# A change to a kernel

A Trainium2 kernel in Tile. Each change is traced through the code before it is run; then its result is given, and at the end why.

## The inputs

From the reference program:

~~~python
kernel_name = 'mk_decoder_postln_d2_seqx_r4_07ccd0'
~~~

The reference program's inputs, by name, type and shape:

~~~text
x: float32 [16, 128, 256]
ctx_1024: float32 [16, 128, 256]
mask_Bx1x1xS2_if1: int32 [16, 1, 1, 128]
L0_attn_c_attn_w: float32 [768, 256]
L0_attn_c_attn_b: float32 [768]
L0_attn_q2l_w: float32 [32, 16]
L0_attn_q2l_b: float32 [32]
L0_attn_kv2l_w: float32 [32, 16]
L0_attn_kv2l_b: float32 [32]
L0_attn_l2o_w: float32 [16, 32]
L0_attn_l2o_b: float32 [16]
L0_attn_wqk_w: float32 [32, 32]
L0_attn_wqk_b: float32 [32]
L0_attn_cproj_w: float32 [256, 256]
L0_attn_cproj_b: float32 [256]
L0_xattn_Wq: float32 [256, 256]
L0_xattn_bq: float32 [256]
L0_xattn_Wk: float32 [256, 256]
L0_xattn_bk: float32 [256]
L0_xattn_Wv: float32 [256, 256]
L0_xattn_bv: float32 [256]
L0_xattn_ln_gamma: float32 [256]
L0_xattn_ln_beta: float32 [256]
L0_ffn_w_gate: float32 [704, 256]
L0_ffn_w_up: float32 [704, 256]
L0_ffn_w_down: float32 [256, 704]
L1_attn_w_attn: float32 [512, 256]
L1_attn_b_attn: float32 [512]
L1_attn_w_k2: float32 [256, 256]
L1_attn_b_k2: float32 [256]
L1_attn_w_proj: float32 [256, 256]
L1_attn_b_proj: float32 [256]
L1_xattn_Wq: float32 [256, 256]
L1_xattn_bq: float32 [256]
L1_xattn_Wk: float32 [256, 256]
L1_xattn_bk: float32 [256]
L1_xattn_Wv: float32 [256, 256]
L1_xattn_bv: float32 [256]
L1_xattn_Wo: float32 [256, 256]
L1_xattn_bo: float32 [256]
L1_xattn_W1: float32 [256, 1024]
L1_xattn_b1: float32 [1024]
L1_xattn_W2: float32 [1024, 256]
L1_xattn_b2: float32 [256]
L1_xattn_g1: float32 [256]
L1_xattn_be1: float32 [256]
L1_xattn_g2: float32 [256]
L1_xattn_be2: float32 [256]
L1_ffn_weight: float32 [256, 256]
L1_ffn_bias: float32 [256]
~~~

## The kernel

This version passes the check below. Parts that the changes do not touch are left out, as marked.

~~~python
from contextlib import ExitStack
import concourse.bass as bass
import concourse.tile as tile
from concourse import mybir
from concourse.masks import make_causal_mask, make_identity
from concourse._compat import with_exitstack
F32 = mybir.dt.float32
BF16 = mybir.dt.bfloat16
I32 = mybir.dt.int32
U32 = mybir.dt.uint32
AF = mybir.ActivationFunctionType
ALU = mybir.AluOpType
AX = mybir.AxisListType
B, T, D, H, HD, LAT = 16, 128, 256, 16, 16, 32
P = 128
NS = 4
W3 = 3 * 4
VW = HD + 1
FF = 704
NFC = 6
HID = 1024
EPS = 1e-5
COLS = [
# ... lines 24 to 26 left out
ROWS = [
# ... lines 28 to 30 left out
def _places(parts):
    at, out = 0, {}
    for name, n in parts:
        out[name] = slice(at, at + n)
        at += n
    return out, at
COL, NCOL = _places(COLS)
ROW, NROW = _places(ROWS)
ARRAYS = [
# ... lines 40 to 52 left out
    def __init__(self):
        self.free = dict(PE=0.0, V=0.0, S=0.0, GP=0.0, Q=0.0)
        self.wrote, self.read = {}, {}
        self.mode = None
        self.last = 0.0
    @staticmethod
    def key(ap):
        t = getattr(ap, "tensor", None)
        return getattr(t, "name", None) if t is not None else getattr(ap, "name", None)
    def run(self, eng, out, ins, cost, after=0.0):
        at = self.free[eng]
        k = self.key(out)
        for by, when in (self.wrote.get(k, (eng, 0.0)), self.read.get(k, (eng, 0.0))):
# ... lines 66 to 70 left out
        self.free[eng] = end
# ... lines 72 to 75 left out
    def done(self, ap):
        return max(t.get(self.key(ap), ("", 0.0))[1] for t in (self.wrote, self.read))
def _cols(ap):
    n = 1
    for s in ap.shape[1:]:
        n *= s
    return n
class Timed:
    def __init__(self, clock, name, engine):
        self._c, self._n, self._e = clock, name, engine
        self.engine = engine.engine
    def _cost(self, op, out, ins):
# ... lines 88 to 102 left out
        if self._n == "V":
# ... lines 104 to 106 left out
            ps = any("ps" in str(Clock.key(i)) for i in ins)
            return 0.16 + n / (1920.0 if one and not ps else 960.0), 0.0
        if op == "tensor_tensor":
            return (0.57 if n == 1 else 0.2 + n * 0.00205), 0.0
        return 0.2 + n * 0.0008, 0.0
    def __getattr__(self, op):
        f = getattr(self._e, op)
        def call(*args, **kw):
            aps = [v for v in list(args) + list(kw.values()) if hasattr(v, "dtype") and hasattr(v, "shape")]
            cost, after = self._cost(op, aps[0], aps[1:])
            self._c.run(self._n, aps[0], aps[1:], cost, after)
            return f(*args, **kw)
        return call
@with_exitstack
def decoder_kernel(ctx: ExitStack, tc: tile.TileContext, a: dict, out: bass.AP):
    nc = tc.nc
    clock = Clock()
    V, S, PE, GP = (
        Timed(clock, n, e) for n, e in (("V", nc.vector), ("S", nc.scalar), ("PE", nc.tensor), ("GP", nc.gpsimd))
    )
    const = ctx.enter_context(tc.tile_pool(name="const", bufs=1))
    own = ctx.enter_context(tc.tile_pool(name="own", bufs=1))
    wk = ctx.enter_context(tc.tile_pool(name="wk", bufs=2))
    sm = ctx.enter_context(tc.tile_pool(name="sm", bufs=4))
    ps_s = ctx.enter_context(tc.tile_pool(name="ps_s", bufs=4, space=bass.MemoryType.PSUM))
    ps_p = ctx.enter_context(tc.tile_pool(name="ps_p", bufs=4, space=bass.MemoryType.PSUM))
    w = {}
    def load(name, queue, shape=None, src=None):
        w[name] = const.tile(list(shape or a[name].shape), F32, tag=name, name=name)
        queue.dma_start(out=w[name], in_=a[name] if src is None else src)
    def load_heads(name, at=0, n=H, queue=nc.sync):
        key = f"{name}{at}" if at else name
        t = w[key] = const.tile([P, 2, n * HD + HD], F32, tag=key, name=key)
        GP.memset(t[:, :, n * HD :], 0.0)
        src = a[name][:, :, 32 * at : 32 * (at + n)].rearrange("p k (h d) -> p k h d", d=32)
        for kc in range(2):
            queue.dma_start(
                out=t[:, kc, : n * HD].rearrange("p (h d) -> p h d", d=HD), in_=src[:, kc, :, :HD]
            )
    incoming = {}
    def load_input(b):
        t = wk.tile([P, 2, P], F32, tag="xin", name=f"xT_in_{b}", bufs=2)
        nc.sync.dma_start(out=t, in_=a["xT"][:, :, b * T : (b + 1) * T])
        u = wk.tile([P, D], F32, tag="x0", name=f"x_in_{b}", bufs=2)
        nc.sync.dma_start(out=u, in_=a["x"][b])
        incoming[b] = (t, u)
    def raw(tag, shape, src, queue):
        t = own.tile(list(shape), F32, tag=tag, name=f"raw_{tag}")
        queue.dma_start(out=t, in_=src)
        return t
    load("w_qkv", nc.sync, (P, 2, 2 * D), a["w_qkv"][:, :, : 2 * D])
    load("cols", nc.scalar)
    load_input(0)
    raw_v = raw("A3", (P, 2, D), a["w_qkv"][:, :, 2 * D :], nc.scalar)
    raw_l2o = raw("B3", (P, 4 * VW), a["w_l2o"], nc.scalar)
    for name in ("w_kv2l", "w_q2l", "w_q2l_p", "w_kv2l_p"):
        load(name, nc.scalar)
    for name in ("cosT", "sinT", "w_wqk"):
        load(name, nc.sync)
    rows = const.tile([P, NROW], F32, tag="rows", name="rows")
    nc.gpsimd.dma_start(out=rows, in_=a["rows"].partition_broadcast(P))
    load("w_cproj", nc.sync)
    for name in ("w_x0q", "w_x0kv", "blk"):
        load(name, nc.sync)
    cols = w["cols"]
    def col(name, i=0):
        s = COL[name].start + i
        return cols[:, s : s + 1]
    def row(name):
        return rows[:, ROW[name]]
    ident = const.tile([P, P], F32, tag="ident", name="ident")
    make_identity(nc, ident)
    ident_b = const.tile([P, P], BF16, tag="ident_b", name="ident_b")
    GP.tensor_copy(ident_b, ident)
    causal, causal_t = (const.tile([P, P], BF16, tag=n, name=n) for n in ("causal", "causal_t"))
    cm = wk.tile([P, P], F32, tag="bd", name="cm", bufs=1)
    for m, sign in ((causal, 1), (causal_t, -1)):
        GP.memset(cm, 0.0)
        nc.gpsimd.affine_select(
            out=cm, in_=cm, compare_op=ALU.is_ge, fill=-1e30, base=0, pattern=[[-sign, P]], channel_multiplier=sign
        )
        GP.tensor_copy(m, cm)
    strict = const.tile([P, P], F32, tag="strict", name="strict")
    GP.memset(strict, 1.0)
    nc.gpsimd.affine_select(
        out=strict, in_=strict, compare_op=ALU.is_gt, fill=0.0, base=0, pattern=[[1, P]], channel_multiplier=-1
    )
    half = const.tile([P, 1], F32, tag="half", name="half")
    GP.memset(half, -0.5)
    pick = const.tile([P, 4], BF16, tag="pick", name="pick")
    GP.memset(pick, 0.0)
    for r in range(4):
        for i in range(3):
            nc.gpsimd.affine_select(
                out=pick, in_=pick, compare_op=ALU.not_equal, fill=1.0, base=-32 * r - 4 * i, pattern=[[-1, 4]],
                channel_multiplier=1,
            )
    maxima = [const.tile([P, 4, 32], BF16, tag=f"maxima{i}", name=f"maxima{i}") for i in range(2)]
    for t in maxima:
        GP.memset(t, 0.0)
    errors = [const.tile([P, 8, 4, HD], F32, tag=f"errors{i}", name=f"errors{i}") for i in range(2)]
    for t in errors:
        GP.memset(t, 0.0)
    ones3 = const.tile([P, P], BF16, tag="ones3", name="ones3")
    GP.memset(ones3, 1.0)
    terms = const.tile([P, 1], F32, tag="terms", name="terms")
    GP.memset(terms, 0.0)
    for r in range(4):
        for i, term in enumerate((-998244352.0, -1753088.0, -2560.0)):
            nc.gpsimd.affine_select(
                out=terms, in_=terms, compare_op=ALU.not_equal, fill=term, base=-32 * r - i, pattern=[[0, 1]],
                channel_multiplier=1,
            )
    turns = {}
    def turn(name, n):
        turns[name] = turns.get(name, -1) + 1
        return turns[name] % n
    rings = {}
    def ring(pool, tag, bufs, shape, dtype, name):
        t = pool.tile(shape, dtype, tag=tag, name=name, bufs=bufs)
        held = rings.setdefault(tag, [])
        if len(held) >= bufs:
            old = min(held, key=clock.done)
            held.remove(old)
            clock.read[Clock.key(t)] = ("", clock.done(old))
        held.append(t)
        return t
    def psum(pool, tag, shape, name, dtype=F32):
        t = ring(pool, tag, 4, [P, 512], F32, "ps_" + name)
        if dtype != F32:
            t = t.bitcast(dtype)
        n = 1
        for s in shape:
            n *= s
        v = t[:, :n]
        if len(shape) == 2:
            v = v.rearrange("p (a b) -> p a b", b=shape[1])
        elif len(shape) == 3:
            v = v.rearrange("p (a b c) -> p a b c", b=shape[1], c=shape[2])
        return v
    def bank(shape, name, dtype=F32):
        return psum(ps_p, "p", shape, name, dtype)
    def work(tag, bufs, shape, name, dtype=F32):
        return ring(wk, tag, bufs, shape, dtype, name)
    def mine(s, tag, shape, name, dtype=F32):
        return ring(own, f"{tag}{s}", 1, shape, dtype, name)
    def small(n, tag, name, bufs=4):
        return ring(sm, tag, bufs, [P, n], F32, name)
    def layernorm(dst, h, name):
        st = small(6, "bnst", f"st_{name}")
        V.bn_stats(st, h)
        mv = small(2, "bnmv", f"mv_{name}")
        V.bn_aggr(mv, st)
        ve = small(1, "ve", f"ve_{name}")
        V.tensor_scalar(ve, mv[:, 1:2], EPS, None, ALU.add)
        r = small(1, "rstd", f"rstd_{name}")
        GP.tensor_tensor(r, ve, half, ALU.pow)
        yield ("V",)
        V.tensor_scalar(dst, h, mv[:, 0:1], r, ALU.subtract, ALU.mult)
    def layernorm_affine(dst, h, g, be, name):
        yield from layernorm(dst, h, name)
        GP.tensor_tensor(dst, dst, row(g), ALU.mult)
        GP.tensor_tensor(dst, dst, row(be), ALU.add)
    xs = {}
    def new_x(b, s, name):
        k = turn(f"x{s}", 2)
        return mine(s, f"x{k}_", [P, D], f"x_{name}_{b}")
    def transposed(src, n_chunks, dst, name):
        for c0 in range(0, n_chunks, 4):
            n = min(4, n_chunks - c0)
            t = bank((n, P), f"tr_{name}_{c0}")
            for i in range(n):
                PE.transpose(t[:, i, :], src[:, (c0 + i) * P : (c0 + i + 1) * P], ident)
            S.copy(dst[:, c0 : c0 + n, :], t)
    def project_heads(p, weight, rhs):
        for c in range(4):
            for kc in range(2):
                for r in range(4):
                    at = (4 * c + r) * HD
                    PE.matmul(
                        p[32 * r : 32 * r + 32, c, :], lhsT=weight[:, kc, at : at + 32], rhs=rhs[:, kc, :],
                        start=(kc == 0), stop=(kc == 1),
                    )
    def project(p, stationary, rhs):
        for c in range(p.shape[1]):
            for kc in range(2):
                PE.matmul(p[:, c, :], lhsT=stationary(c, kc), rhs=rhs[:, kc, :], start=(kc == 0), stop=(kc == 1))
    def by_groups(ss, lhsT, rhs, start, stop):
        for c in range(4):
            for r in range(4):
                PE.matmul(ss[r][:, c, :], lhsT=lhsT(r, c), rhs=rhs(r, c), start=start, stop=stop and c == 3)
    def quad(name):
        return [psum(ps_s, "s", (4, P), f"{name}_{r}") for r in range(4)]
    def attention(b, s, q, k, kd, v, masked, name):
        def begin(ss, transposed_):
            if masked is None:
                for r in range(4):
                    PE.matmul(
                        ss[r], lhsT=ident_b, rhs=(causal_t if transposed_ else causal).unsqueeze(1).to_broadcast([P, 4, P]),
                        start=True, stop=False,
                    )
            else:
                for r in range(4):
                    m = masked[32 * r : 32 * r + 3, :]
                    o = ones3[32 * r : 32 * r + 3, :]
                    PE.matmul(
                        ss[r], lhsT=m if transposed_ else o,
                        rhs=(o if transposed_ else m).unsqueeze(1).to_broadcast([3, 4, P]), start=True, stop=False,
                    )
        yield "PE", "quad"
        ss = quad(f"s_{name}")
        begin(ss, False)
        rs = [slice(32 * r, 32 * r + kd) for r in range(4)]
        by_groups(ss, lambda r, c: q[rs[r], c, :], lambda r, c: k[rs[r], c, :], False, True)
        nm = small(16, "nm", f"nm_{name}")
        for r in range(4):
            V.tensor_reduce(nm[:, 4 * r : 4 * r + 4], ss[r], AX.X, ALU.max, negate=True)
        nm = nm.rearrange("p (r c) -> p r c", c=4)
        mx = maxima[turn("maxima", 2)]
        left = [small(16, "left", f"left{i}_{name}").rearrange("p (r c) -> p r c", c=4) for i in range(2)]
        V.tensor_copy(mx[:, :, 0:4], nm)
        V.tensor_tensor(left[0], nm, mx[:, :, 0:4], ALU.subtract)
# ... lines 329 to 331 left out
        t = bank((P,), f"tm_{name}", BF16)
        PE.transpose(t, mx.rearrange("p r c -> p (r c)"), ident_b)
        mT = work("mT", 2, [P, P], f"mT_{name}", BF16)
        V.tensor_copy(mT, t)
        yield "PE", "quad", "e"
        st = quad(f"st_{name}")
        begin(st, True)
        by_groups(st, lambda r, c: k[rs[r], c, :], lambda r, c: q[rs[r], c, :], False, False)
        w3 = [slice(32 * r, 32 * r + W3) for r in range(4)]
        by_groups(
            st, lambda r, c: pick[w3[r], c : c + 1].to_broadcast([W3, P]), lambda r, c: mT[w3[r], :], False, True
        )
        e = []
        for r in range(4):
            e.append(work("e", 8, [P, 4, P], f"e_{name}_{r}"))
            S.activation(e[r], st[r], AF.Exp)
        yield "PE", "p"
        yp = bank((4, P), f"yp_{name}")
        for c in range(4):
            for r in range(4):
                h = 4 * c + r
                PE.matmul(
                    yp[32 * r : 32 * r + 32, c, :], lhsT=v[:, h * VW : h * VW + 32], rhs=e[r][:, c, :],
                    start=True, stop=True,
                )
        release("e", e)
        ys = work("t2", 3, [P, 4, P], f"ys_{name}")
        S.copy(ys, yp)
        yield "PE", "p"
        t = bank((4, P), f"ty_{name}")
        for c in range(4):
            PE.transpose(t[:, c, :], ys[:, c, :], ident)
        t = t.rearrange("p c (r d) -> p c r d", d=32)
        ri = small(16, "ri", f"ri_{name}").rearrange("p (c r o) -> p c r o", c=4, r=4)
        V.reciprocal(ri, t[:, :, :, HD : HD + 1])
        y = mine(s, "y", [P, D], f"y_{name}")
        V.tensor_tensor(
            y.rearrange("p (c r d) -> p c r d", c=4, r=4), t[:, :, :, :HD], ri.to_broadcast([P, 4, 4, HD]), ALU.mult
        )
        return y
    def with_bias(b, s, name):
        t = mine(s, "z", [P, D], f"xb_{name}_{b}")
        GP.tensor_tensor(t, xs[b], row(name), ALU.add)
        return t
    def features(y, s, name):
        yield "PE", "p"
        yT = mine(s, "yT", [P, 2, P], f"yT_{name}")
        transposed(y, 2, yT, name)
        return yT
    def out_proj(yT, weight, residual, s, name):
        yield "PE", "p"
        p = bank((D,), f"op_{name}")
        for c in range(2):
            PE.matmul(p, lhsT=yT[:, c, :], rhs=weight[:, c, :], start=(c == 0), stop=(c == 1))
        h = mine(s, "yT", [P, D], f"h_{name}")
        V.tensor_tensor(h, p, residual, ALU.add)
        return h
    def to_grid(dst, src, n, size, top, least, magic, low, name):
        width = n * size
        s3 = src.rearrange("p (n s) -> p n s", s=size)
        am, sc, rc = (small(n, f"{k}{n}", f"{k}_{name}", 2) for k in ("am", "sc", "rc"))
        V.tensor_reduce(am, s3, AX.X, ALU.max, apply_absolute_value=True)
        V.tensor_scalar(sc, am, 1.0 / top, least, ALU.mult, ALU.max)
        V.reciprocal(rc, sc)
        if low is not None:
            V.tensor_scalar(rc, rc, low, None, ALU.mult)
        big = width > D
        xn = dst if big else work("fa", 1, [P, width], f"fa_{name}")
        x3 = xn.rearrange("p (n s) -> p n s", s=size)
        V.tensor_tensor(x3, s3, rc.unsqueeze(2).to_broadcast([P, n, size]), ALU.mult)
        st = work("fC" if big else "fc", 1, [P, width], f"fc_{name}")
        V.tensor_scalar(st.bitcast(U32), xn.bitcast(U32), 0x7F800000, None, ALU.bitwise_and)
        V.tensor_scalar(st, st, 1.0, magic, ALU.max, ALU.mult)
        if low is None:
            ab = work("ft", 1, [P, width], f"ft_{name}")
            S.activation(ab, xn, AF.Abs)
            V.scalar_tensor_tensor(xn, ab, -(2.0**-23), xn, ALU.mult, ALU.add)
        V.tensor_tensor(xn, xn, st, ALU.add)
        V.tensor_tensor(xn, xn, st, ALU.subtract)
        V.tensor_tensor(
            dst.rearrange("p (n s) -> p n s", s=size), x3, sc.unsqueeze(2).to_broadcast([P, n, size]), ALU.mult
        )
    def fp4(dst, src, width, name):
        to_grid(dst, src, width // 16, 16, 6.0, 1e-12, 1.5 * 2.0**22, 1.0 - 2.0**-23, name)
    def fp6(dst, src, width, name):
        to_grid(dst, src, width // 32, 32, 7.5, 1e-30, 1.5 * 2.0**20, None, name)
    wv = const.tile([P, 2, H * VW], F32, tag="wv", name="wv")
    def fold_values():
        t = bank((4, P), "fold_t")
        for kc in range(2):
            for oc in range(2):
                PE.transpose(t[:, 2 * kc + oc, :], raw_v[:, kc, oc * P : (oc + 1) * P], ident)
        vT = work("e", 8, [P, 4, P], "fold_vT")
        S.copy(vT, t)
        t = bank((P,), "fold_k")
        PE.transpose(t, w["w_kv2l"], ident)
        kT = work("fa", 1, [P, P], "fold_kT")
        S.copy(kT, t)
        p = bank((4 * VW,), "fold_m")
        PE.matmul(p, lhsT=kT, rhs=raw_l2o, start=True, stop=True)
        m = work("e", 8, [P, 8 * VW], "fold_md")
        GP.memset(m, 0.0)
        S.copy(m[:64, : 4 * VW], p[:64, :])
        S.copy(m[64:, 4 * VW :], p[64:, :])
        for kc in range(2):
            p = bank((H * VW,), f"fold_w{kc}")
            for oc in range(2):
                PE.matmul(
                    p[:, oc * 8 * VW : (oc + 1) * 8 * VW], lhsT=vT[:, 2 * kc + oc, :], rhs=m, start=True, stop=True
                )
            S.copy(wv[:, kc, :], p)
        p = bank((H * VW,), "fold_b")
        for oc in range(2):
            PE.matmul(
                p[:, oc * 8 * VW : (oc + 1) * 8 * VW], lhsT=col("qkv", 4 + oc).to_broadcast([P, P]), rhs=m,
                start=True, stop=False,
            )
            for i in range(2):
                at = (2 * oc + i) * 4 * VW
                PE.matmul(
                    p[:, at : at + 4 * VW], lhsT=col("kv2l").to_broadcast([P, P]), rhs=raw_l2o, start=False, stop=(i == 1)
                )
        V.tensor_tensor(row("l2o"), p, row("l2o"), ALU.add)
    def values(s, name):
        v = mine(s, "v", [P, H * VW + HD], f"v_{name}")
        GP.memset(v[:, H * VW :], 0.0)
        return v
    def l0_attn(b, s):
        yield ("PE", "p")
        if b + 1 < B:
            load_input(b + 1)
        xT, xs[b] = incoming.pop(b)
        p = bank((4, P), f"qk_{b}")
        project(p, lambda c, kc: w["w_qkv"][:, kc, c * P : (c + 1) * P], xT)
        qk = mine(s, "A", [P, 4, P], f"qk_{b}")
        for c in range(4):
            S.activation(qk[:, c, :], p[:, c, :], AF.Identity, bias=col("qkv", c))
        p = bank((H * VW,), f"v0_{b}")
        for kc in range(2):
            PE.matmul(p, lhsT=xT[:, kc, :], rhs=wv[:, kc, :], start=(kc == 0), stop=(kc == 1))
        v = values(s, f"a0_{b}")
        V.tensor_tensor(v[:, : H * VW], p, row("l2o"), ALU.add)
        cos = w["cosT"].unsqueeze(1).to_broadcast([P, 2, P])
        sin = w["sinT"].unsqueeze(1).to_broadcast([P, 2, P])
        q = mine(s, "B", [P, 4, P], f"q0_{b}")
        k = mine(s, "C", [P, 4, P], f"k0_{b}")
        rot = mine(s, "D", [P, 4, P], f"rot_{b}")
        for what, at, dst in (("q2l", 0, rot), ("kv2l", 2, k)):
            yield "PE", "p2"
            ps = [bank((4, P), f"lat{i}_{what}_{b}") for i in range(2)]
            for i in range(2):
                for c in range(2):
                    for half_ in range(2):
                        rs = slice(64 * half_, 64 * half_ + 64)
                        PE.matmul(
                            ps[half_][:, 2 * c + i, :], lhsT=w["w_" + what + ("_p" if i else "")][rs, :],
                            rhs=qk[rs, at + c, :], start=True, stop=True,
                        )
            ro = [work("t2", 3, [P, 4, P], f"rope{i}_{what}_{b}") for i in range(2)]
            for half_ in range(2):
                for i, (bias, tab) in enumerate(((what, cos), (what + "_p", sin))):
                    V.scalar_tensor_tensor(
                        ro[i][:, half_::2, :], ps[half_][:, i::2, :], col(bias), tab, ALU.add, ALU.mult
                    )
            GP.tensor_tensor(dst, ro[0], ro[1], ALU.add)
        xb = with_bias(b, s, "cproj")
        yield "PE", "p"
        p = bank((4, P), f"qfk_{b}")
        PE.matmul(p, lhsT=w["w_wqk"], rhs=rot, start=True, stop=True)
        S.activation(q, p, AF.Identity, bias=wqk_b, scale=LAT**-0.5)
        y = yield from attention(b, s, q, k, LAT, v, None, f"a0_{b}")
        yT = yield from features(y, s, f"a0_{b}")
        h = yield from out_proj(yT, w["w_cproj"], xb, s, f"a0_{b}")
        xs[b] = new_x(b, s, "a0")
        yield from layernorm(xs[b], h, f"a0_{b}")
    def context(b, s, name):
        t = mine(s, "ctx", [P, 2, P], f"ctx_{name}_{b}")
        nc.sync.dma_start(out=t, in_=a["ctxT"][:, :, b * T : (b + 1) * T])
        return t
    def l0_xattn(b, s):
        ctx_ = context(b, s, "x0")
        yield "PE", "p"
        p = bank((2 * D,), f"x0kv_{b}")
        for kc in range(2):
            PE.matmul(p, lhsT=ctx_[:, kc, :], rhs=w["w_x0kv"][:, kc, :], start=(kc == 0), stop=(kc == 1))
        kv = mine(s, "A", [P, 2 * D], f"kv_{b}")
        V.tensor_tensor(kv, p, row("x0kv"), ALU.add)
        xT = yield from features(xs[b], s, f"x0_{b}")
        yield "PE", "p"
        p2 = bank((2, P), f"x0m_{b}")
        for c in range(2):
            PE.matmul(
                p2[:, c, :], lhsT=kv[:, c * P : (c + 1) * P], rhs=kv[:, D + c * P : D + (c + 1) * P],
                start=True, stop=True,
            )
        bd = work("bd", 1, [P, 2, P], f"bd_{b}")
        V.tensor_tensor(bd, p2, w["blk"].unsqueeze(1).to_broadcast([P, 2, P]), ALU.mult)
        p = bank((2, P), f"x0q_{b}")
        project(p, lambda c, kc: w["w_x0q"][:, kc, c * P : (c + 1) * P], xT)
        qT = mine(s, "z", [P, 2, P], f"x0q_{b}")
        for c in range(2):
# ... lines 533 to 535 left out
        for c in range(2):
            PE.matmul(p3[:, c, :], lhsT=qT[:, c, :], rhs=bd[:, c, :], start=True, stop=True)
        h = mine(s, "yT", [P, D], f"h_x0_{b}")
        V.tensor_tensor(h, p3.rearrange("p a b -> p (a b)"), xs[b], ALU.add)
# ... lines 540 to 542 left out
        yield ("V",)
        xs[b] = new_x(b, s, "x0")
        yield from layernorm(xs[b], z, f"x0_{b}")
    gu = const.tile([P, 2, 2, FF], F32, tag="gu", name="gu")
    down = const.tile([P, NFC, D], F32, tag="down", name="qw_down")
    wf = const.tile([P, 2, D], F32, tag="qw_f1", name="qw_f1")
    def quantised_weights():
        yield ("V",)
        for which, name in enumerate(("w_gate", "w_up")):
            for j in range(NFC):
                n = min(P, FF - j * P)
                q = work("wq", 1, [P, D], f"raw_{name}_{j}")
                nc.scalar.dma_start(out=q, in_=a[name][:, j, :])
                fp4(q, q, D, f"{name}_{j}")
                yield "PE", "p"
                t = bank((2, P), f"wt_{name}_{j}")
                for kc in range(2):
                    PE.transpose(t[:, kc, :], q[:, kc * P : (kc + 1) * P], ident)
                S.copy(gu[:, which, :, j * P : j * P + n], t[:, :, :n])
                yield ("V",)
        for j in range(2):
            q = mine(NS - 1, "A", [P, FF], f"raw_down_{j}")
            nc.scalar.dma_start(out=q, in_=a["w_down"][:, j, :])
            fp4(q, q, FF, f"down_{j}")
            for f0 in (0, 4):
                yield "PE", "p"
                t = bank((4, P), f"wt_down_{j}_{f0}")
                for f in range(f0, min(f0 + 4, NFC)):
                    n = min(P, FF - f * P)
                    PE.transpose(t[:n, f - f0, :], q[:, f * P : f * P + n], ident)
                if f0 == 0:
                    S.copy(down[:, 0:4, j * P : (j + 1) * P], t)
                else:
                    S.copy(down[:, 4, j * P : (j + 1) * P], t[:, 0, :])
                    S.copy(down[:64, 5, j * P : (j + 1) * P], t[:64, 1, :])
            yield ("V",)
        release("gu", [gu, down])
        release("place", [gu])
        for j in range(2):
            q = work("wq", 1, [P, D], f"raw_f1_{j}")
            nc.scalar.dma_start(out=q, in_=a["w_f1"][:, j, :])
            fp6(q, q, D, f"wf1_{j}")
            yield "PE", "p"
            transposed(q, 2, wf[:, :, j * P : (j + 1) * P], f"wf1_{j}")
            yield ("V",)
    def l0_ffn(b, s):
        yield "V", "gu"
        q = mine(s, "y", [P, D], f"xq_{b}")
        fp4(q, xs[b], D, f"x_{b}")
        qT = yield from features(q, s, f"xq_{b}")
        h = mine(s, "A", [P, FF], f"hh_{b}")
        w2 = FF // 2
        for j in range(2):
            cs = slice(j * w2, (j + 1) * w2)
            yield "PE", "p2"
            pg, pu = (bank((w2,), f"{n}_{b}_{j}") for n in ("pg", "pu"))
            for which, p in enumerate((pg, pu)):
                for kc in range(2):
                    PE.matmul(p, lhsT=qT[:, kc, :], rhs=gu[:, which, kc, cs], start=(kc == 0), stop=(kc == 1))
            si = work("silu", 1, [P, w2], f"silu_{b}_{j}")
            S.activation(si, pg, AF.Silu)
            V.tensor_tensor(h[:, cs], si, pu, ALU.mult)
        yield ("V",)
        fp4(h, h, FF, f"h_{b}")
        yield "PE", "p2"
        hT = mine(s, "D", [P, NFC, P], f"hT_{b}")
        transposed(h, 4, hT, f"hq_{b}")
        t = bank((2, P), f"tr_hq_{b}_5")
        for f in (4, 5):
            n = min(P, FF - f * P)
            PE.transpose(t[:n, f - 4, :], h[:, f * P : f * P + n], ident)
        S.copy(hT[:, 4, :], t[:, 0, :])
        S.copy(hT[:64, 5, :], t[:64, 1, :])
        yield "PE", "p"
        p = bank((D,), f"dn_{b}")
        for f in range(NFC):
            n = min(P, FF - f * P)
            PE.matmul(p, lhsT=hT[:n, f, :], rhs=down[:n, f, :], start=(f == 0), stop=(f == NFC - 1))
        r = mine(s, "yT", [P, D], f"h_f0_{b}")
        V.tensor_tensor(r, p, xs[b], ALU.add)
        xs[b] = new_x(b, s, "f0")
        yield from layernorm(xs[b], r, f"f0_{b}")
    def l1_attn(b, s):
        xT = yield from features(xs[b], s, f"x1a_{b}")
        ahead = mine(s, "ctx", [P, D], f"ahead_{b}")
        nc.sync.dma_start(out=ahead[: P - 1, :], in_=xs[b][1:P, :])
        sc = HD**-0.5
        q = mine(s, "B", [P, 4, P], f"a1q_{b}")
# ... lines 631 to 661 left out
        ss = quad(f"ma_{b}")
        rs = [slice(32 * r, 32 * r + HD) for r in range(4)]
# ... lines 664 to 689 left out
    def l1_xattn(b, s):
        ctx_ = context(b, s, "x1")
        mi = work("mi", 2, [P, P], f"mi_{b}", I32)
        nc.sync.dma_start(out=mi, in_=a["mask"][:, b * T : (b + 1) * T].partition_broadcast(P))
        q = mine(s, "B", [P, 4, P], f"x1q_{b}")
        k = mine(s, "C", [P, 4, P], f"x1k_{b}")
        yield "PE", "p"
        mb = work("mb", 2, [P, P], f"mb_{b}")
        V.tensor_scalar(mb, mi, 0.0, None, ALU.not_equal)
        mr = mine(s, "mr", [P, P], f"mr_{b}", BF16)
        V.tensor_scalar(mr, mi, 0.0, terms, ALU.is_equal, ALU.mult)
        p = bank((4, P), f"x1k_{b}")
        project_heads(p, w["w_x1k"], ctx_)
        for c in range(4):
            S.activation(k[:, c, :], p[:, c, :], AF.Identity, bias=col("x1k", c))
        GP.tensor_tensor(k, k, mb.unsqueeze(1).to_broadcast([P, 4, P]), ALU.mult)
        yield "PE", "p"
        p = bank((H * VW,), f"x1v_{b}")
        for kc in range(2):
            PE.matmul(p, lhsT=ctx_[:, kc, :], rhs=w["w_x1v"][:, kc, :], start=(kc == 0), stop=(kc == 1))
        v = values(s, f"x1_{b}")
        V.tensor_tensor(v[:, : H * VW], p, row("x1v"), ALU.add)
        xb = with_bias(b, s, "x1o")
        xT = yield from features(xs[b], s, f"x1_{b}")
        yield "PE", "p"
        p = bank((4, P), f"x1q_{b}")
        project_heads(p, w["w_x1q"], xT)
        V.scalar_tensor_tensor(q, p, HD**-0.5, x1q_b.unsqueeze(2).to_broadcast([P, 4, P]), ALU.mult, ALU.add)
        y = yield from attention(b, s, q, k, HD, v, mr, f"x1_{b}")
        yT = yield from features(y, s, f"x1y_{b}")
        h = yield from out_proj(yT, w["w_x1o"], xb, s, f"x1_{b}")
        t = mine(s, "z", [P, D], f"x1_{b}")
        yield from layernorm_affine(t, h, "g1", "be1", f"x1i_{b}")
        tT = yield from features(t, s, f"x1t_{b}")
        ff = mine(s, "A", [P, 8, P], f"ff_{b}")
        for i in range(2):
            yield "PE", "p"
            p = bank((4, P), f"ff_{b}_{i}")
            project(p, lambda c, kc: w["w_1"][:, kc, (4 * i + c) * P : (4 * i + c + 1) * P], tT)
            for c in range(4):
                S.activation(ff[:, 4 * i + c, :], p[:, c, :], AF.Relu, bias=col("b1", 4 * i + c))
        GP.tensor_tensor(t, t, row("x1b2"), ALU.add)
        yield "PE", "p"
        p = bank((D,), f"ff2_{b}")
        for c in range(8):
            PE.matmul(p, lhsT=ff[:, c, :], rhs=w["w_2"][:, c, :], start=(c == 0), stop=(c == 7))
        h = mine(s, "yT", [P, D], f"h_ff_{b}")
        V.tensor_tensor(h, p, t, ALU.add)
        z = mine(s, "y", [P, D], f"z_x1_{b}")
        yield from layernorm_affine(z, h, "g2", "be2", f"x1j_{b}")
        GP.tensor_tensor(z, z, xs[b], ALU.add)
        yield ("V",)
        xs[b] = new_x(b, s, "x1")
        yield from layernorm(xs[b], z, f"x1_{b}")
    def l1_ffn(b, s):
        yield ("V",)
        xb = with_bias(b, s, "f1")
        q = mine(s, "y", [P, D], f"f1q_{b}")
        fp6(q, xs[b], D, f"f1_{b}")
        qT = yield from features(q, s, f"f1_{b}")
        h = yield from out_proj(qT, wf, xb, s, f"f1_{b}")
        y = mine(s, "y", [P, D], f"out_{b}")
        yield from layernorm(y, h, f"f1_{b}")
        nc.sync.dma_start(out=out[b], in_=y)
    def stages(b, s):
        yield from l0_attn(b, s)
        yield from l0_xattn(b, s)
        yield from l0_ffn(b, s)
        yield from l1_attn(b, s)
        yield from l1_xattn(b, s)
        yield from l1_ffn(b, s)
        release(f"place{s}", [xs[b]])
    free = {"e": [0.0, 0.0], "err": [0.0, 0.0], "gu": []}
    for s in range(NS):
        free[f"place{s}"] = [0.0] if s < NS - 1 else []
    def release(name, tiles):
        if name == "place":
            name = f"place{NS - 1}"
        at = max(clock.done(t) for t in tiles)
        free[name].extend([at] * (B if name == "gu" else 1))
    class Run:
        def __init__(self, age, gen, need):
            self.age, self.gen, self.need, self.ready = age, gen, need, 0.0
        def start(self):
            at = max(self.ready, clock.free[self.need[0]])
            for n in self.need[1:]:
                if n == "quad" or n[0] == "p" and n in ("p", "p2"):
                    held = sorted(clock.done(t) for t in rings.get("s" if n == "quad" else "p", []))
                    k = 4 if n == "quad" else int(n[1:] or 1)
                    if len(held) == 4:
                        at = max(at, held[k - 1])
                elif not free[n]:
                    return None
                else:
                    at = max(at, min(free[n]))
            return at
        def step(self):
            for n in self.need[1:]:
                if n in free:
                    free[n].remove(min(free[n]))
            clock.last = 0.0
            self.need = next(self.gen, None)
            self.ready = clock.last
    with tc.manual_schedule(engines={PE.engine, V.engine, S.engine, GP.engine}):
        wqk_b = const.tile([P, 1], F32, tag="wqk_b", name="wqk_b")
        GP.tensor_scalar(wqk_b, col("wqk"), LAT**-0.5, None, ALU.mult)
        a1q_b, x1q_b, k2b = (const.tile([P, 4], F32, tag=n, name=n) for n in ("a1q_b", "x1q_b", "k2b"))
        GP.tensor_scalar(a1q_b, cols[:, COL["a1q"]], HD**-0.5, None, ALU.mult)
        GP.tensor_scalar(x1q_b, cols[:, COL["x1q"]], HD**-0.5, None, ALU.mult)
        GP.tensor_scalar(k2b, cols[:, COL["a1k2"]], HD**-0.5 * 0.01, None, ALU.mult)
        fold_values()
        GP.tensor_tensor(row("a1p"), row("a1p"), row("a1p"), ALU.add)
        for name, at in (("w_a1qk", 0), ("w_a1qk", H), ("w_a1k2", 0)):
            load_heads(name, at)
        load("w_a1p", nc.sync)
        for name in ("w_x1q", "w_x1k"):
            load_heads(name)
        for name in ("w_x1v", "w_x1o", "w_1", "w_2"):
            load(name, nc.sync)
        runs = [Run(0.5, quantised_weights(), ("V",))]
        runs += [Run(b, stages(b, b % NS), ("PE", f"place{b % NS}")) for b in range(B)]
        while runs:
            able = [(r.start(), r.age, r) for r in runs]
            able = [r for r in able if r[0] is not None]
            first = min(r[0] for r in able)
            run = min((r for r in able if r[0] <= first + 0.3), key=lambda r: r[1])[2]
            run.step()
            if run.need is None:
                runs.remove(run)
def _arrays(i):
    import numpy as np
    f = np.float32
    def split(m):
        return np.ascontiguousarray(m.reshape(-1, P, m.shape[1]).transpose(1, 0, 2))
    def heads32(m):
        o = np.zeros((H, 32) + m.shape[1:], f)
        o[:, :HD] = m.reshape((H, HD) + m.shape[1:])
        return o.reshape((512,) + m.shape[1:])
    def diag(m, n, times=1):
        r, c = m.shape
        o = np.zeros((n * r, n * c), f)
        for k in range(n):
            o[k * r : (k + 1) * r, k * c : (k + 1) * c] = m
        return np.concatenate([o] * times, 0)
    def ones17(m, one):
        o = np.full(m.shape[:-1] + (H, VW), one, f)
        o[..., :HD] = m.reshape(m.shape[:-1] + (H, HD))
        return o.reshape(m.shape[:-1] + (H * VW,))
    swap = np.arange(LAT) ^ 1
    L0 = {k[8:]: v for k, v in i.items() if k.startswith("L0_attn_")}
# ... lines 840 to 843 left out
    ang = np.repeat(np.outer(np.arange(T, dtype=f), inv).astype(f), 2, axis=-1)
    sign = np.where(np.arange(LAT) % 2 == 0, f(-1), f(1))
    cosT = np.tile(np.cos(ang).T, (4, 1)).astype(f)
    sinT = np.tile((np.sin(ang) * sign).T, (4, 1)).astype(f)
    blk = np.kron(np.eye(8, dtype=f), np.full((HD, HD), HD**-0.5, f))
    sel = np.zeros((P, 1), f)
    sel[HD::32] = 1.0
    x1q = heads32(X1["bq"]).reshape(4, P).T.copy()
    x1q[HD::32] = HD**0.5
    cols = {
        "qkv": L0["c_attn_b"].reshape(6, P).T,
        "q2l": np.tile(L0["q2l_b"], 4)[:, None], "q2l_p": np.tile(L0["q2l_b"][swap], 4)[:, None],
        "kv2l": np.tile(L0["kv2l_b"], 4)[:, None], "kv2l_p": np.tile(L0["kv2l_b"][swap], 4)[:, None],
        "wqk": np.tile(L0["wqk_b"], 4)[:, None],
# ... lines 858 to 862 left out
    rows = {
        "l2o": ones17(np.tile(L0["l2o_b"], H), 1.0), "cproj": L0["cproj_b"],
# ... lines 865 to 868 left out
    def pad(m):
        o = np.zeros((NFC * P, m.shape[1]), f)
        o[:FF] = m
        return split(o)
# ... lines 873 to 895 left out
def kernel(**inputs):
# ... lines 897 to 904 left out
    for name, shape in ARRAYS:
# ... lines 906 to 908 left out
        args[name] = nc.dram_tensor(f"in_{name}_dram", v.shape, _mybir.dt.from_np(v.dtype), kind="ExternalInput").ap()
    res = nc.dram_tensor("out_0_dram", (B, T, D), F32, kind="ExternalOutput").ap()
# ... lines 911 to 915 left out
~~~

## The check

Each version is built for the chip and then run in the instruction-level simulator with its race detector on. The run must end, and the outputs must be finite and agree with the reference within bounds. A version can fail by a data race, a semaphore race, a deadlock, NaN or inf, wrong values, a read of memory that it has not written, or a refusal by the build. The simulator fills memory that was never written with NaN and refuses most reads of bytes that still belong to an earlier tile. Tile gives a tile its slot at its first write; tiles of one tag take their slots in the order in which the code first writes them, while other ready work may be reordered; a deadlock over slots is found when the kernel is built.

## Change 1, to the kernel above

~~~diff
--- before.py
+++ after.py
@@ -145,28 +145,42 @@
             )
     incoming = {}
     def load_input(b):
-        t = wk.tile([P, 2, P], F32, tag="xin", name=f"xT_in_{b}", bufs=2)
+        t = wk.tile([P, 2, P], F32, tag="xin", name=f"xT_in_{b}", bufs=3)
         nc.sync.dma_start(out=t, in_=a["xT"][:, :, b * T : (b + 1) * T])
-        u = wk.tile([P, D], F32, tag="x0", name=f"x_in_{b}", bufs=2)
+        u = wk.tile([P, D], F32, tag="x0", name=f"x_in_{b}", bufs=3)
         nc.sync.dma_start(out=u, in_=a["x"][b])
         incoming[b] = (t, u)
-    def raw(tag, shape, src, queue):
-        t = own.tile(list(shape), F32, tag=tag, name=f"raw_{tag}")
+    def raw(pool, tag, shape, src, queue, **kw):
+        t = pool.tile(list(shape), F32, tag=tag, name=f"raw_{tag}", **kw)
         queue.dma_start(out=t, in_=src)
         return t
     load("w_qkv", nc.sync, (P, 2, 2 * D), a["w_qkv"][:, :, : 2 * D])
     load("cols", nc.scalar)
     load_input(0)
-    raw_v = raw("A3", (P, 2, D), a["w_qkv"][:, :, 2 * D :], nc.scalar)
-    raw_l2o = raw("B3", (P, 4 * VW), a["w_l2o"], nc.scalar)
-    for name in ("w_kv2l", "w_q2l", "w_q2l_p", "w_kv2l_p"):
+    for name in ("w_q2l", "w_q2l_p"):
         load(name, nc.scalar)
-    for name in ("cosT", "sinT", "w_wqk"):
+    for name in ("cosT", "sinT"):
+        load(name, nc.sync)
+    raw_v = raw(wk, "e", (P, 2, D), a["w_qkv"][:, :, 2 * D :], nc.scalar, bufs=8)
+    raw_l2o = raw(own, "D0", (P, 4 * VW), a["w_l2o"], nc.sync)
+    for name in ("w_kv2l", "w_kv2l_p", "w_wqk"):
         load(name, nc.sync)
     rows = const.tile([P, NROW], F32, tag="rows", name="rows")
     nc.gpsimd.dma_start(out=rows, in_=a["rows"].partition_broadcast(P))
+    load_input(1)
+    load_input(2)
+    raws = {"w_gate": [], "w_up": []}
+    for name, at, tag, n in (
+        ("w_gate", 0, "A", 4), ("w_gate", 4, "B", 2), ("w_up", 0, "C", 2), ("w_up", 2, "D", 2), ("w_up", 4, "y", 2)
+    ):
+        src = a[name][:, at : at + n, :]
+        if tag == "y":
+            t = raw(wk, "t2", (P, n, D), src, nc.sync, bufs=3)
+        else:
+            t = raw(own, f"{tag}{NS - 1}", (P, n, D), src, nc.sync)
+        raws[name] += [(t, i, at + i) for i in range(0, n, 2)]
     load("w_cproj", nc.sync)
-    for name in ("w_x0q", "w_x0kv", "blk"):
+    for name in ("w_x0kv", "w_x0q", "blk"):
         load(name, nc.sync)
     cols = w["cols"]
     def col(name, i=0):
@@ -178,14 +192,13 @@
     make_identity(nc, ident)
     ident_b = const.tile([P, P], BF16, tag="ident_b", name="ident_b")
     GP.tensor_copy(ident_b, ident)
-    causal, causal_t = (const.tile([P, P], BF16, tag=n, name=n) for n in ("causal", "causal_t"))
+    causal = const.tile([P, P], BF16, tag="causal", name="causal")
     cm = wk.tile([P, P], F32, tag="bd", name="cm", bufs=1)
-    for m, sign in ((causal, 1), (causal_t, -1)):
-        GP.memset(cm, 0.0)
-        nc.gpsimd.affine_select(
-            out=cm, in_=cm, compare_op=ALU.is_ge, fill=-1e30, base=0, pattern=[[-sign, P]], channel_multiplier=sign
-        )
-        GP.tensor_copy(m, cm)
+    GP.memset(cm, 0.0)
+    nc.gpsimd.affine_select(
+        out=cm, in_=cm, compare_op=ALU.is_ge, fill=-1e30, base=0, pattern=[[-1, P]], channel_multiplier=1
+    )
+    GP.tensor_copy(causal, cm)
     strict = const.tile([P, P], F32, tag="strict", name="strict")
     GP.memset(strict, 1.0)
     nc.gpsimd.affine_select(
@@ -299,14 +312,12 @@
         return [psum(ps_s, "s", (4, P), f"{name}_{r}") for r in range(4)]
     def attention(b, s, q, k, kd, v, masked, name):
         def begin(ss, transposed_):
-            if masked is None:
-                for r in range(4):
+            for r in range(4):
+                if masked is None:
                     PE.matmul(
-                        ss[r], lhsT=ident_b, rhs=(causal_t if transposed_ else causal).unsqueeze(1).to_broadcast([P, 4, P]),
-                        start=True, stop=False,
+                        ss[r], lhsT=ident_b, rhs=causal.unsqueeze(1).to_broadcast([P, 4, P]), start=True, stop=False
                     )
-            else:
-                for r in range(4):
+                else:
                     m = masked[32 * r : 32 * r + 3, :]
                     o = ones3[32 * r : 32 * r + 3, :]
                     PE.matmul(
@@ -335,16 +346,26 @@
         V.tensor_copy(mT, t)
         yield "PE", "quad", "e"
         st = quad(f"st_{name}")
-        begin(st, True)
-        by_groups(st, lambda r, c: k[rs[r], c, :], lambda r, c: q[rs[r], c, :], False, False)
+        if masked is not None:
+            begin(st, True)
         w3 = [slice(32 * r, 32 * r + W3) for r in range(4)]
-        by_groups(
-            st, lambda r, c: pick[w3[r], c : c + 1].to_broadcast([W3, P]), lambda r, c: mT[w3[r], :], False, True
-        )
+        for c in range(4):
+            for r in range(4):
+                PE.matmul(st[r][:, c, :], lhsT=k[rs[r], c, :], rhs=q[rs[r], c, :], start=masked is None, stop=False)
+            for r in range(4):
+                PE.matmul(
+                    st[r][:, c, :], lhsT=pick[w3[r], c : c + 1].to_broadcast([W3, P]), rhs=mT[w3[r], :],
+                    start=False, stop=masked is None or c == 3,
+                )
         e = []
         for r in range(4):
             e.append(work("e", 8, [P, 4, P], f"e_{name}_{r}"))
             S.activation(e[r], st[r], AF.Exp)
+            if masked is None:
+                GP.affine_select(
+                    out=e[r], in_=e[r], compare_op=ALU.is_ge, fill=0.0, base=0, pattern=[[0, 4], [1, P]],
+                    channel_multiplier=-1,
+                )
         yield "PE", "p"
         yp = bank((4, P), f"yp_{name}")
         for c in range(4):
@@ -389,7 +410,7 @@
     def to_grid(dst, src, n, size, top, least, magic, low, name):
         width = n * size
         s3 = src.rearrange("p (n s) -> p n s", s=size)
-        am, sc, rc = (small(n, f"{k}{n}", f"{k}_{name}", 2) for k in ("am", "sc", "rc"))
+        am, sc, rc = (small(n, k, f"{k}_{name}", 2) for k in ("am", "sc", "rc"))
         V.tensor_reduce(am, s3, AX.X, ALU.max, apply_absolute_value=True)
         V.tensor_scalar(sc, am, 1.0 / top, least, ALU.mult, ALU.max)
         V.reciprocal(rc, sc)
@@ -417,22 +438,26 @@
         to_grid(dst, src, width // 32, 32, 7.5, 1e-30, 1.5 * 2.0**20, None, name)
     wv = const.tile([P, 2, H * VW], F32, tag="wv", name="wv")
     def fold_values():
+        yield "PE", "p"
         t = bank((4, P), "fold_t")
         for kc in range(2):
             for oc in range(2):
                 PE.transpose(t[:, 2 * kc + oc, :], raw_v[:, kc, oc * P : (oc + 1) * P], ident)
         vT = work("e", 8, [P, 4, P], "fold_vT")
         S.copy(vT, t)
+        yield "PE", "p"
         t = bank((P,), "fold_k")
         PE.transpose(t, w["w_kv2l"], ident)
         kT = work("fa", 1, [P, P], "fold_kT")
         S.copy(kT, t)
+        yield "PE", "p"
         p = bank((4 * VW,), "fold_m")
         PE.matmul(p, lhsT=kT, rhs=raw_l2o, start=True, stop=True)
         m = work("e", 8, [P, 8 * VW], "fold_md")
         GP.memset(m, 0.0)
         S.copy(m[:64, : 4 * VW], p[:64, :])
         S.copy(m[64:, 4 * VW :], p[64:, :])
+        yield "PE", "p2"
         for kc in range(2):
             p = bank((H * VW,), f"fold_w{kc}")
             for oc in range(2):
@@ -452,25 +477,27 @@
                     p[:, at : at + 4 * VW], lhsT=col("kv2l").to_broadcast([P, P]), rhs=raw_l2o, start=False, stop=(i == 1)
                 )
         V.tensor_tensor(row("l2o"), p, row("l2o"), ALU.add)
+        release("wv", [rows, wv])
     def values(s, name):
         v = mine(s, "v", [P, H * VW + HD], f"v_{name}")
         GP.memset(v[:, H * VW :], 0.0)
         return v
     def l0_attn(b, s):
-        yield ("PE", "p")
-        if b + 1 < B:
-            load_input(b + 1)
+        yield "PE", "p"
         xT, xs[b] = incoming.pop(b)
         p = bank((4, P), f"qk_{b}")
         project(p, lambda c, kc: w["w_qkv"][:, kc, c * P : (c + 1) * P], xT)
         qk = mine(s, "A", [P, 4, P], f"qk_{b}")
         for c in range(4):
             S.activation(qk[:, c, :], p[:, c, :], AF.Identity, bias=col("qkv", c))
+        yield "PE", "p", "wv"
         p = bank((H * VW,), f"v0_{b}")
         for kc in range(2):
             PE.matmul(p, lhsT=xT[:, kc, :], rhs=wv[:, kc, :], start=(kc == 0), stop=(kc == 1))
         v = values(s, f"a0_{b}")
         V.tensor_tensor(v[:, : H * VW], p, row("l2o"), ALU.add)
+        if b + 3 < B:
+            load_input(b + 3)
         cos = w["cosT"].unsqueeze(1).to_broadcast([P, 2, P])
         sin = w["sinT"].unsqueeze(1).to_broadcast([P, 2, P])
         q = mine(s, "B", [P, 4, P], f"q0_{b}")
@@ -548,21 +575,26 @@
     wf = const.tile([P, 2, D], F32, tag="qw_f1", name="qw_f1")
     def quantised_weights():
         yield ("V",)
+        downs = []
         for which, name in enumerate(("w_gate", "w_up")):
-            for j in range(NFC):
-                n = min(P, FF - j * P)
-                q = work("wq", 1, [P, D], f"raw_{name}_{j}")
-                nc.scalar.dma_start(out=q, in_=a[name][:, j, :])
-                fp4(q, q, D, f"{name}_{j}")
+            for t, i, j in raws[name]:
+                q = t[:, i : i + 2, :].rearrange("p j d -> p (j d)")
+                fp4(q, q, 2 * D, f"{name}_{j}")
                 yield "PE", "p"
-                t = bank((2, P), f"wt_{name}_{j}")
+                p = bank((4, P), f"wt_{name}_{j}")
+                for jj in range(2):
+                    for kc in range(2):
+                        PE.transpose(p[:, 2 * kc + jj, :], q[:, jj * D + kc * P : jj * D + (kc + 1) * P], ident)
+                n = min(2 * P, FF - j * P)
                 for kc in range(2):
-                    PE.transpose(t[:, kc, :], q[:, kc * P : (kc + 1) * P], ident)
-                S.copy(gu[:, which, :, j * P : j * P + n], t[:, :, :n])
+                    S.copy(
+                        gu[:, which, kc, j * P : j * P + n],
+                        p[:, 2 * kc : 2 * kc + 2, :].rearrange("p j n -> p (j n)")[:, :n],
+                    )
                 yield ("V",)
-        for j in range(2):
-            q = mine(NS - 1, "A", [P, FF], f"raw_down_{j}")
-            nc.scalar.dma_start(out=q, in_=a["w_down"][:, j, :])
+            downs.append(mine(NS - 1, "AD"[which], [P, FF], f"raw_down_{which}"))
+            nc.sync.dma_start(out=downs[which], in_=a["w_down"][:, which, :])
+        for j, q in enumerate(downs):
             fp4(q, q, FF, f"down_{j}")
             for f0 in (0, 4):
                 yield "PE", "p"
@@ -579,12 +611,12 @@
         release("gu", [gu, down])
         release("place", [gu])
         for j in range(2):
-            q = work("wq", 1, [P, D], f"raw_f1_{j}")
-            nc.scalar.dma_start(out=q, in_=a["w_f1"][:, j, :])
+            q = work("t2", 3, [P, D], f"raw_f1_{j}")
+            nc.sync.dma_start(out=q, in_=a["w_f1"][:, j, :])
+            yield ("V",)
             fp6(q, q, D, f"wf1_{j}")
             yield "PE", "p"
             transposed(q, 2, wf[:, :, j * P : (j + 1) * P], f"wf1_{j}")
-            yield ("V",)
     def l0_ffn(b, s):
         yield "V", "gu"
         q = mine(s, "y", [P, D], f"xq_{b}")
@@ -759,14 +791,14 @@
         yield from l1_xattn(b, s)
         yield from l1_ffn(b, s)
         release(f"place{s}", [xs[b]])
-    free = {"e": [0.0, 0.0], "err": [0.0, 0.0], "gu": []}
+    free = {"e": [0.0, 0.0], "err": [0.0, 0.0], "gu": [], "wv": []}
     for s in range(NS):
         free[f"place{s}"] = [0.0] if s < NS - 1 else []
     def release(name, tiles):
         if name == "place":
             name = f"place{NS - 1}"
         at = max(clock.done(t) for t in tiles)
-        free[name].extend([at] * (B if name == "gu" else 1))
+        free[name].extend([at] * (B if name in ("gu", "wv") else 1))
     class Run:
         def __init__(self, age, gen, need):
             self.age, self.gen, self.need, self.ready = age, gen, need, 0.0
@@ -790,14 +822,13 @@
             clock.last = 0.0
             self.need = next(self.gen, None)
             self.ready = clock.last
-    with tc.manual_schedule(engines={PE.engine, V.engine, S.engine, GP.engine}):
+    with tc.manual_schedule(engines={PE.engine, V.engine, S.engine, GP.engine, nc.sync.engine}):
         wqk_b = const.tile([P, 1], F32, tag="wqk_b", name="wqk_b")
         GP.tensor_scalar(wqk_b, col("wqk"), LAT**-0.5, None, ALU.mult)
         a1q_b, x1q_b, k2b = (const.tile([P, 4], F32, tag=n, name=n) for n in ("a1q_b", "x1q_b", "k2b"))
         GP.tensor_scalar(a1q_b, cols[:, COL["a1q"]], HD**-0.5, None, ALU.mult)
         GP.tensor_scalar(x1q_b, cols[:, COL["x1q"]], HD**-0.5, None, ALU.mult)
         GP.tensor_scalar(k2b, cols[:, COL["a1k2"]], HD**-0.5 * 0.01, None, ALU.mult)
-        fold_values()
         GP.tensor_tensor(row("a1p"), row("a1p"), row("a1p"), ALU.add)
         for name, at in (("w_a1qk", 0), ("w_a1qk", H), ("w_a1k2", 0)):
             load_heads(name, at)
@@ -806,7 +837,7 @@
             load_heads(name)
         for name in ("w_x1v", "w_x1o", "w_1", "w_2"):
             load(name, nc.sync)
-        runs = [Run(0.5, quantised_weights(), ("V",))]
+        runs = [Run(-1, fold_values(), ("PE",)), Run(0.5, quantised_weights(), ("V",))]
         runs += [Run(b, stages(b, b % NS), ("PE", f"place{b % NS}")) for b in range(B)]
         while runs:
             able = [(r.start(), r.age, r) for r in runs]
~~~

### Trace

1. The diff, hunk by hunk.
 - `load_input`: tags `xin`, `x0` go from 2 to 3 slots, 1 KiB per partition each.
 - `raw` takes a pool. `raw_v` moves to `e` (8 slots), `raw_l2o` to `D0`. Inputs 1 and 2 are preloaded. Gate and up weights are loaded into `A3`, `B3`, `C3`, `D3` and one `t2` slot.
 - `causal_t` is dropped; only `causal` is built.
 - `attention`: unmasked `st` has no mask matmul, each column group `c` starts and stops on its own, and `GP.affine_select` zeroes `e[r]`.
 - `to_grid`: tags `am`, `sc`, `rc` are shared across widths.
 - `fold_values` becomes a generator that releases `wv`.
 - `l0_attn`: waits for `wv`; `load_input(b + 3)` comes after the v0 add.
 - `quantised_weights`: chunk pairs; `raw_down` in `A3`/`D3` and `raw_f1` in `t2`, all on `nc.sync`.
 - `free` gains `wv`; `nc.sync.engine` joins `manual_schedule`; `fold_values` becomes a Run of age -1.

2. PSUM groups in `st`, unmasked. At c=0, `start=masked is None` is True for the k·q matmul into columns 0-127 of bank r, then the pick matmul adds with `stop` True. At c=1 the next start clears the written bits of the whole 2 KiB bank. The Trainium skill's PSUM page says that such a start clears bits and not data, so closed columns 0-127 keep their sums. Only one group is open in a bank at a time, through c=3. For the masked case `begin(st, True)` covers all 512 columns first and the rest accumulate.

3. Does the select mask the right side? `st` holds keys on partitions and queries on the free axis. `pattern=[[0, 4], [1, P]]`, multiplier -1 gives query - key >= 0 kept, else 0. At key 5, query 4: -1, zeroed. The row maximum is still taken over causal scores, so a later key may give an exponent above 1; overflow would need a gap near 88, and no printed line suggests that. `e[r]` is in SBUF, legal for GpSimd. `v`'s ones column still sums the masked `e`.

4. Is `causal_t` read elsewhere? Printed uses are gone; parts of `attention` and `l1_attn` are left out, so nothing is concluded from them.

5. Weight chunks. Gate entries are (A3,0,0), (A3,2,2), (B3,0,4); up entries are (C3,0,0), (D3,0,2), (t2,0,4). `fp4(q, q, 2 * D)` has width 512 > 256, so it works in place with `fC`. The transpose goes to `p[:, 2 * kc + jj, :]`, and the copy takes `n = min(256, 704 - 128 j)`: 256, 256, 192. Columns 512-703 of `gu` are filled. `A3` holds 1024 floats, matched by `ff`; 704 floats fit `D3`, whose `hT` needs 768. The run for b=3 waits on `place3`, released after the down weights, so slot 3 is not used early.

6. Fold. `raw_l2o` sits in `D0`, whose next tile is `rot` of b=0, and that comes after `yield "PE", "p", "wv"`. `release("wv", [rows, wv])` is the last line of `fold_values`, and 16 tokens serve 16 runs. `raw_v`, `vT` and `m` take three of the eight `e` slots and are finished before any attention. The reads of `wv` and `row("l2o")` follow their writes in code.

7. `t2`: a raw chunk plus one `ys` plus two ropes would be four tiles in three slots. The second rope would then wait for PE transposes of `ys`, which do not need that rope. This is pressure, not by itself a cycle.

8. Space: `xin` and `x0` add 2048 bytes; `causal_t` (256) and `wq` (1024) go, and the small tags shrink. Growth is under 1 KiB, and the total cannot be formed.

9. Now the `x0` slots under the ordered sync queue. Inputs 0, 1, 2 fill three slots. In run 0, after `V.tensor_tensor(v[:, : H * VW], p, row("l2o"), ALU.add)`, `load_input(3)` is emitted. Its `xT` part needs the slot of `xT_in_0`, whose matmuls were already emitted. Its `u` part needs an `x0` slot. `x_in_0` is still to be read by `xb = with_bias(b, s, "cproj")`, which follows two `yield "PE", "p2"` steps. `x_in_1` and `x_in_2` are also live. So the DMA waits for `with_bias(0)`. Middle trip b=5: `x_in_5`, `x_in_6`, `x_in_7` are live and `load_input(8)` waits for `with_bias(5)`. The last emitter is b=12, the same way.

10. What can stand behind that wait? Sync is now in `manual_schedule`, so its DMAs issue in code order. Between run b's load and its `with_bias`, other runs are stepped. An older run a may finish `layernorm`, emit `context` (`nc.sync.dma_start(out=t, in_=a["ctxT"]...)`), then in its next step emit the `x0kv` matmuls on PE. If that happens before run b's kv2l step:
 - PE: `x0kv` of a waits for `ctx`.
 - sync: `ctx` is behind `x_in_{b+3}`.
 - `x_in_{b+3}` waits for `with_bias(b)` on GP.
 - `with_bias(b)` is behind the kv2l rope add on GP, which needs V, which needs run b's kv2l matmuls on PE, behind `x0kv` of a.
This closes a cycle.

11. Does the step chooser prevent it? It takes among the starts within 0.3 of the first the lowest age, so older runs win ties. Run b needs two banks (`p2`), run a only one. Run b's readiness after q2l includes four V ropes and a GP add of 512 columns (0.2 + 512·0.00205 = 1.25), so several microseconds pass. DMAs on `nc.sync` are not timed by the clock, so the consumer step looks ready as soon as the layernorm ends. No token ties ctx consumers to `with_bias`.

12. More openings of the same form: `l1_xattn` emits `ctx` and `mi`, then V reads `mi` ahead of run b's ropes; `raw_f1` is loaded, then read by `fp6` one V step later. In the version before, the load came at the start of `l0_attn` for b+1, needed the slot of input b-1, and sync was not held to code order.

13. Weighing. Arithmetic, masking, PSUM groups and weight layout close. The open fault is the sync queue parked on `x_in_{b+3}` across run b's rope steps, in thirteen windows with older runs active. The exact interleaving depends on costs partly left out, so it is likely rather than certain. The forecast is a deadlock found at the build; if no window is hit, the version would pass.

Verdict before the run: it deadlocks (chance of passing: 40 in 100).

### Result

The version deadlocked.

~~~text
DeadlockException: Deadlock detected!
Tile x_in_6_1278 (needed by I-1279, InstDMACopy from kernel.py::151) is waiting for a slot of tag 'x0' of pool 'wk' (bufs=3); all of that tag's slots are held by x_in_3_381, x_in_4_394, x_in_5_441.
If the tiles on a line above must be live at the same time, raise bufs= for their tag or give some of them another tag.
  line 942, in kernel: with _tile.TileContext(nc) as tc:
~~~

## Trying a fix

Steps 9 and 10 found this: the message is their case b=3, where `x_in_6` waits on the in-order sync queue for `x0`, held by `x_in_3`, `x_in_4`, `x_in_5`. `load_input(b + 3)` must follow `with_bias(b, s, "cproj")`, the last reader of `x_in_b`.

~~~diff
--- before.py
+++ after.py
@@ -497,6 +497,4 @@
         v = values(s, f"a0_{b}")
         V.tensor_tensor(v[:, : H * VW], p, row("l2o"), ALU.add)
-        if b + 3 < B:
-            load_input(b + 3)
         cos = w["cosT"].unsqueeze(1).to_broadcast([P, 2, P])
         sin = w["sinT"].unsqueeze(1).to_broadcast([P, 2, P])
@@ -523,4 +521,6 @@
             GP.tensor_tensor(dst, ro[0], ro[1], ALU.add)
         xb = with_bias(b, s, "cproj")
+        if b + 3 < B:
+            load_input(b + 3)
         yield "PE", "p"
         p = bank((4, P), f"qfk_{b}")
~~~

Each later load now follows a bias add that frees one `x0` slot, so its slot wait points only backward in code order. `load_input` is untimed, so the chooser's order and the space total stay the same. `incoming.pop(3)` comes after the down weights, when run 0 should be past its bias add. The remaining risk is a later wait hidden by this one, on `t2` or `mi`, or a race. A pass is likelier than not. Chance of passing: 74 in 100.

The patched version passed the check.

The run confirms that the patch cures the fault for the check; the patched version was not run on a chip. The three slots and the ordered sync queue stay. Only the `xT` load could have run beside the two rope steps; in change 1 the `x` load had to wait for a bias add emitted after it in any case. `mi` has a like form, two slots and a yield before `V.tensor_scalar(mb, mi, ...)`, but the check passed with it as it is. The preloads and the moved weights passed only together, so no hunk is proven alone.

## Why change 1 failed

Deciding rule, from the code and the message: on manually ordered queues, a write must not wait for a slot whose last reader is emitted later, when work that this reader depends on, directly or through its own queue, stands behind the waiting write. Before the change, `nc.sync.engine` was outside `manual_schedule`, so a parked load did not hold later sync DMAs to code order. Which instructions closed the cycle behind the load is inferred.

On a chip. The build stops while the instructions are being ordered, so no program exists and nothing reaches a chip.

The trace in hindsight. The forecast was right, and steps 9 and 10 decided it.

Step 13 is false in "thirteen windows with older runs active". The thirteen emitters are b=0 to 12, but run 0 has no older stage run, so step 10's form has at most twelve windows.

The build got past the loads of inputs 3, 4 and 5, and the fourth emitter stuck. Which of the openings in steps 10 and 12 closed the cycle stays likely only, and step 11 rested partly on left-out costs. The pass of the patched version settles step 7's `t2` doubt and step 8's space doubt for the check, since it keeps those tags and slot counts.

To carry over. When a prefetch moves inside a generator stage and its DMA queue becomes manually ordered, check that the last reader of the slot it reuses is emitted before it. If that reader comes later, check that nothing it depends on, directly or through its own queue, can be queued behind the prefetch, also by other runs at the yields between.
